# A change to a kernel

A Trainium2 kernel in Tile for eight cores. Each change is traced through the code before it is run; then its result is given, and at the end why.

## The inputs

From the reference program:

~~~python
kernel_name = 'mk_sandwich_d1_jaxref_r8_81556a'
~~~

The reference program's inputs, by name, type and shape, before any split over the cores:

~~~text
L0_attn_hidden_states: bfloat16 [8, 256, 512]
L0_attn_w_in: bfloat16 [1284, 512]
L0_attn_conv_w: bfloat16 [768, 4]
L0_attn_conv_b: bfloat16 [768]
L0_attn_A_log: bfloat16 [4]
L0_attn_D: bfloat16 [4]
L0_attn_dt_bias: bfloat16 [4]
L0_attn_w_out: bfloat16 [512, 512]
L0_attn_ln1_w: bfloat16 [512]
L0_attn_ln2_w: bfloat16 [512]
L0_attn_gate_w: bfloat16 [1792, 512]
L0_attn_up_w: bfloat16 [1792, 512]
L0_attn_down_w: bfloat16 [512, 1792]
L0_ffn_W_up: bfloat16 [512, 512]
L0_ffn_gate_w: bfloat16 [4, 512]
L0_ffn_expert_bias: bfloat16 [4]
L0_ffn_lora_A: bfloat16 [4, 8, 512]
L0_ffn_lora_B: bfloat16 [4, 512, 8]
~~~

## The kernel

This version passes the check below.

~~~python
import math
from contextlib import ExitStack
from concourse import mybir
F32 = mybir.dt.float32
BF = mybir.dt.bfloat16
H16 = mybir.dt.float16
AF = mybir.ActivationFunctionType
OP = mybir.AluOpType
ET = mybir.EngineType
GROUPS = [list(range(8))]
EPS = 1e-5
DT_SCALE = 2.0 ** -8
Y_SCALE = 2.0 ** -7
O_SCALE = 2.0 ** -15
EPS_O = EPS * O_SCALE * O_SCALE
def input_shard_spec():
    a = ("core_a", "core_b", "hbm")
    return {
        "L0_attn_hidden_states": (a, None, None),
        "L0_attn_w_out": (a, None),
        "L0_attn_gate_w": (a, None),
        "L0_attn_up_w": (a, None),
        "L0_attn_down_w": (a, None),
        "L0_ffn_W_up": (a, None),
    }
def kernel(tc, ins, outs):
    nc = tc.nc
    V, S, T, G = nc.vector, nc.scalar, nc.tensor, nc.gpsimd
    A = lambda n: ins["L0_attn_" + n]
    F = lambda n: ins["L0_ffn_" + n]
    out = outs[0]
    fl = lambda t: t.rearrange("p h q -> p (h q)")
    def bcast(ap, n):
        return ap.unsqueeze(2).broadcast_to([ap.shape[0], ap.shape[1], n])
    def mid(ap, n):
        return ap.unsqueeze(1).broadcast_to([ap.shape[0], n, ap.shape[1]])
    with (
        tc.sbuf_pool(name="const", bufs=1) as cp,
        tc.sbuf_pool(name="work", bufs=2) as wp,
        tc.psum_pool(name="tp", bufs=2) as tpp,
        tc.psum_pool(name="mm", bufs=4) as mmp,
        tc.psum_pool(name="po", bufs=1) as pop,
        tc.manual_schedule(engines={ET.PE, ET.DVE, ET.Activation, ET.Pool, ET.SP}),
        ExitStack() as es,
    ):
        def ctile(shape, dt, name):
            return cp.tile(shape, dt, name=name, tag=name)
        def wtile(shape, dt, name):
            return wp.tile(shape, dt, name=name, tag=name)
        def xt(i):
            return pop.tile([128, 1024], BF, name=f"po{i}", tag=f"po{i}")
        def mm():
            return mmp.tile([128, 512], F32, name="mm", tag="mm")
        def ob_psum(c):
            return pop.tile([128, 512], F32, name=f"po{c}", tag=f"po{c}")
        def mmb():
            return mmp.tile([128, 1024], BF, name="mm", tag="mm")
        def tp(dt):
            return tpp.tile([128, 512 if dt == F32 else 1024], dt, name="tp", tag="tp")
        x = ctile([128, 2, 512], BF, "x")
        wn = ctile([128, 10, 512], BF, "wn")
        gn = ctile([112, 2, 512], BF, "gn")
        un = ctile([112, 2, 512], BF, "un")
        won = ctile([128, 512], BF, "won")
        dn = ctile([128, 8, 112], BF, "dn")
        sm = ctile([40, 512], BF, "sm")
        lnv = ctile([8, 128], BF, "lnv")
        cwn = ctile([6, 128, 4], BF, "cwn")
        cbn = ctile([6, 128], BF, "cbn")
        vec4 = ctile([128, 4, 4], BF, "vec4")
        lbn = ctile([128, 4, 32], BF, "lbn")
        win = A("w_in")
        xin = A("hidden_states")[0, :, :]
        dsh = A("down_w")[:, :].rearrange("o (r t c) -> t o r c", r=8, t=2)
        L = nc.sync.dma_start
        for c in range(2):
            L(out=x[:, c, :], in_=xin[c * 128:(c + 1) * 128, :])
        L(out=wn[:, 4:6, :], in_=win[512:768, :].rearrange("(b p) d -> p b d", p=128))
        L(out=sm[0:4, :], in_=win[1280:1284, :])
        L(out=wn[:, 6:8, :], in_=win[768:1024, :].rearrange("(b p) d -> p b d", p=128))
        L(out=wn[:, 8:10, :], in_=win[1024:1280, :].rearrange("(b p) d -> p b d", p=128))
        L(out=gn[:], in_=A("gate_w")[:, :].rearrange("(t p) d -> p t d", p=112))
        L(out=un[:], in_=A("up_w")[:, :].rearrange("(t p) d -> p t d", p=112))
        L(out=won[0:64, :], in_=A("w_out")[:, :])
        L(out=won[64:128, :], in_=F("W_up")[:, :])
        L(out=wn[:, 0:4, :], in_=win[0:512, :].rearrange("(b p) d -> p b d", p=128))
        L(out=dn[0:64], in_=dsh[0])
        L(out=dn[64:128], in_=dsh[1])
        L(out=vec4[:, 2, :], in_=A("D")[:].partition_broadcast(128))
        L(out=sm[4:8, :], in_=F("gate_w")[:, :])
        L(out=sm[8:40, :], in_=F("lora_A")[:, :, :].rearrange("e r h -> (e r) h"))
        L(out=lbn[:], in_=F("lora_B")[:, :, :].rearrange("e (p a) r -> p e (a r)", p=128))
        L(out=vec4[:, 3, :], in_=F("expert_bias")[:].partition_broadcast(128))
        idb = ctile([128, 128], BF, "idb")
        idh = ctile([128, 128], H16, "idh")
        ids = ctile([128, 128], BF, "ids")
        tri = ctile([128, 128], BF, "tri")
        m1 = ctile([128, 128], BF, "m1")
        ones = ctile([128, 256], BF, "ones")
        idf = ctile([128, 128], F32, "idf")
        half = ctile([128, 1], F32, "half")
        mhalf = ctile([128, 2], F32, "mhalf")
        epsx = ctile([128, 2], F32, "epsx")
        epso = ctile([128, 1], F32, "epso")
        two4 = ctile([128, 4], F32, "two4")
        xp = ctile([128, 6, 259], H16, "xp")
        econ = ctile([128, 4], F32, "econ")
        ebf = ctile([128, 4], F32, "ebf")
        warm = ctile([128, 1], F32, "warm")
        def diag(t, val):
            G.memset(t[:], 0.0)
            G.affine_select(out=t[:], in_=t[:], compare_op=OP.not_equal, fill=val, base=0, pattern=[[-1, 128]], channel_multiplier=1)
        V.memset(ones[:], 1.0)
        V.memset(warm[:], 1.0)
        V.memset(mhalf[:], -0.5)
        V.memset(half[:], 0.5)
        V.memset(two4[:], 2.0)
        V.memset(econ[:], math.e)
        V.memset(epsx[:, 0:1], EPS)
        V.memset(epsx[:, 1:2], EPS * EPS)
        V.memset(epso[:], EPS_O)
        V.memset(xp[:, :, 0:3], 0.0)
        G.dma_start(out=lnv[0:4, :], in_=A("ln1_w")[:].rearrange("(a p) -> a p", p=128))
        G.dma_start(out=cwn[:], in_=A("conv_w")[:, :].rearrange("(a p) k -> a p k", p=128))
        G.dma_start(out=vec4[:, 1, :], in_=A("A_log")[:].partition_broadcast(128))
        G.dma_start(out=vec4[:, 0, :], in_=A("dt_bias")[:].partition_broadcast(128))
        diag(idb, 1.0)
        diag(idh, 1.0)
        G.dma_start(out=cbn[:], in_=A("conv_b")[:].rearrange("(a p) -> a p", p=128))
        G.dma_start(out=lnv[4:8, :], in_=A("ln2_w")[:].rearrange("(a p) -> a p", p=128))
        S.activation(warm[:], warm[:], AF.Sqrt)
        def dummies(n):
            pw_ = tp(F32)
            for i in range(n):
                T.matmul(pw_[:, 0:256], lhsT=ones[:, 0:128], rhs=ones[:, 0:256], start=True, stop=True)
        def rstd(dst, src):
            G.tensor_tensor(out=dst, in0=src, in1=mhalf[:, 0:src.shape[1]], op=OP.pow)
        dummies(15)
        woT = ctile([128, 8, 4, 64], BF, "woT")
        wuT = ctile([128, 8, 4, 64], BF, "wuT")
        guT = [ctile([128, 8, 8, 112], BF, f"guT{t}") for t in range(2)]
        dT = [ctile([128, 8, 7, 64], BF, f"dT{t}") for t in range(2)]
        allo = [ctile([128, 8, 512], BF, f"allo{c}") for c in range(2)]
        cc = es.enter_context(tc.collective(
            replica_groups=GROUPS, shared_outs=[woT[:], wuT[:], guT[0][:], guT[1][:], dT[0][:], dT[1][:], allo[0][:], allo[1][:]], sems=8))
        def send(n, o, i, pat):
            inc = cc.remote_dma_broadcast_einops(o[:], i[:], remote_sem=cc.sems[n], repeat=pat)
            return lambda: cc.wait_inc(cc.sems[n], inc, acquire=[o[:]])
        wiT = ctile([128, 10, 4, 128], BF, "wiT")
        def win_t(bs, p):
            for j, b in enumerate(bs):
                for k in range(4):
                    T.transpose(p[:, (j * 4 + k) * 128:(j * 4 + k + 1) * 128], wn[:, b, k * 128:(k + 1) * 128], idb[:])
            return p
        def win_e(p, bs, eng):
            eng(wiT[:, bs[0]:bs[-1] + 1].rearrange("p b k m -> p (b k m)"), p[:, 0:len(bs) * 512])
        h0 = ctile([128, 2, 512], H16, "h0")
        xm = ctile([128, 2, 512], H16, "xm")
        h1n = ctile([128, 2, 512], H16, "h1n")
        hT = ctile([128, 4, 256], H16, "hT")
        lnT = ctile([128, 8], F32, "lnT")
        cwT = ctile([128, 6, 4], F32, "cwT")
        cbT = ctile([128, 6], F32, "cbT")
        sT = ctile([128, 4, 40], BF, "sT")
        av = ctile([128, 4], F32, "av")
        mvx = [ctile([128, 2], F32, f"mvx{c}") for c in range(2)]
        vex = [ctile([128, 1], F32, f"vex{c}") for c in range(2)]
        sdx = [ctile([128, 2], F32, f"sdx{c}") for c in range(2)]
        rsx = [ctile([128, 2], F32, f"rsx{c}") for c in range(2)]
        for c in range(2):
            st = wtile([128, 6], F32, "bst")
            V.bn_stats(out=st[:], in_=x[:, c, :])
            V.bn_aggr(out=mvx[c][:], in_=st[:])
            S.activation(sdx[c][:, 1:2], mvx[c][:, 1:2], AF.Sqrt, bias=epsx[:, 1:2], scale=1.0 + EPS)
            S.activation(sdx[c][:, 0:1], mvx[c][:, 1:2], AF.Sqrt, bias=epsx[:, 0:1])
        G.memset(tri[:], 1.0)
        G.affine_select(out=tri[:], in_=tri[:], compare_op=OP.is_ge, fill=0.0, base=0, pattern=[[1, 128]], channel_multiplier=-1)
        G.memset(m1[:], 1.0)
        G.affine_select(out=m1[:], in_=m1[:], compare_op=OP.is_gt, fill=0.0, base=0, pattern=[[-1, 128]], channel_multiplier=1)
        G.tensor_tensor(out=av[:], in0=econ[:], in1=vec4[:, 1, :], op=OP.pow)
        p = mmb()
        T.transpose(p[:, 0:4], lnv[0:4, :], idb[0:4, 0:4])
        for k in range(4):
            T.transpose(p[:, 64 + k * 4:64 + (k + 1) * 4], sm[0:4, k * 128:(k + 1) * 128], idb[0:4, 0:4])
        for k in range(4):
            T.transpose(p[:, 16 + k * 6:16 + (k + 1) * 6], cwn[:, :, k], idb[0:6, 0:6])
        for c in range(2):
            V.reciprocal(out=rsx[c][:], in_=sdx[c][:])
            V.tensor_scalar(out=h1n[:, c, :], in0=x[:, c, :], scalar1=mvx[c][:, 0:1], scalar2=rsx[c][:, 1:2], op0=OP.subtract, op1=OP.mult)
        V.tensor_copy(lnT[:, 0:4], p[:, 0:4])
        V.tensor_copy(cwT[:].rearrange("p b k -> p k b"), p[:, 16:40].rearrange("p (k b) -> p k b", k=4))
        cdg = ctile([128, 4, 4, 128], BF, "cdg")
        def conv_diag(b0):
            G.affine_select(
                out=cdg[:, b0:b0 + 2].rearrange("p b k m -> p (b k) m"),
                in_=bcast(cwT[:, b0:b0 + 2].rearrange("p b k -> p (b k)"), 128),
                compare_op=OP.is_equal, fill=0.0, base=0, pattern=[[0, 8], [-1, 128]], channel_multiplier=1)
        conv_diag(0)
        p45 = win_t((4, 5), xt(0))
        win_e(p45, (4, 5), S.copy)
        S.activation(warm[:], warm[:], AF.Softplus)
        for c in range(2):
            ph = tp(H16)
            for k in range(4):
                T.transpose(ph[:, k * 128:(k + 1) * 128], h1n[:, c, k * 128:(k + 1) * 128], idh[:])
            V.tensor_tensor(
                out=hT[:, :, c * 128:(c + 1) * 128],
                in0=ph[:, 0:512].rearrange("p (k t) -> p k t", k=4),
                in1=bcast(lnT[:, 0:4], 128), op=OP.mult)
            if c == 0:
                V.tensor_copy(sT[:, :, 0:4], p[:, 64:80].rearrange("p (k f) -> p k f", k=4))
                p67 = win_t((6, 7), xt(1))
        win_e(p67, (6, 7), V.tensor_copy)
        p89 = win_t((8, 9), xt(0))
        pd = mm()
        for c in range(2):
            for k in range(4):
                T.matmul(pd[:, c * 4:c * 4 + 4], lhsT=hT[:, k, c * 128:(c + 1) * 128], rhs=sT[:, k, 0:4], start=k == 0, stop=k == 3)
        u = ctile([128, 8], F32, "u")
        dt = ctile([128, 8], F32, "dt")
        a = ctile([128, 8], F32, "a")
        ahb = ctile([128, 8], BF, "ahb")
        al = ctile([128, 8], F32, "al")
        alb = ctile([128, 8], BF, "alb")
        dts = ctile([128, 8], F32, "dts")
        by2 = lambda t: t.rearrange("p (c h) -> p c h", c=2)
        V.tensor_tensor(out=by2(u[:]), in0=by2(pd[:, 0:8]), in1=mid(vec4[:, 0, :], 2), op=OP.add)
        S.activation(dt[:], u[:], AF.Softplus)
        win_e(p89, (8, 9), V.tensor_copy)
        V.scalar_tensor_tensor(out=by2(a[:]), in0=by2(dt[:]), scalar=-1.0, in1=mid(av[:], 2), op0=OP.mult, op1=OP.mult)
        V.tensor_copy(ahb[:], a[:])
        V.tensor_scalar(out=dts[:], in0=dt[:], scalar1=DT_SCALE, scalar2=None, op0=OP.mult)
        V.tensor_tensor(out=al[:], in0=a[:], in1=ahb[:], op=OP.subtract)
        V.tensor_copy(alb[:], al[:])
        rhi = ctile([128, 8, 128], BF, "rhi")
        rlo = ctile([128, 8, 128], BF, "rlo")
        for c in range(2):
            h4 = slice(c * 4, c * 4 + 4)
            G.affine_select(out=rhi[:, h4], in_=bcast(ahb[:, h4], 128), compare_op=OP.is_ge, fill=0.0, base=0, pattern=[[0, 4], [1, 128]], channel_multiplier=-1)
            V.tensor_tensor(out=rlo[:, h4], in0=mid(tri[:], 4), in1=bcast(al[:, h4], 128), op=OP.mult)
        conv_diag(2)
        def inproj(b0):
            pz = mm()
            for j in range(2):
                for k in range(4):
                    T.matmul(pz[:, j * 256:(j + 1) * 256], lhsT=wiT[:, b0 + j, k, :], rhs=hT[:, k, :], start=k == 0, stop=k == 3)
            return pz
        def xp_e(pz, b0, eng):
            eng(xp[:, b0:b0 + 2, 3:259], pz[:].rearrange("p (j t) -> p j t", j=2))
        mwo = ctile([128, 4, 64], BF, "mwo")
        mwu = ctile([128, 4, 64], BF, "mwu")
        mgu = [ctile([128, 8, 112], BF, f"mgu{t}") for t in range(2)]
        md = [ctile([128, 7, 64], BF, f"md{t}") for t in range(2)]
        def gu_t(t):
            p = tp(BF)
            for m, w in enumerate((gn, un)):
                for k in range(4):
                    j = m * 4 + k
                    T.transpose(p[:, j * 112:(j + 1) * 112], w[:, t, k * 128:(k + 1) * 128], idb[0:112, 0:112])
            return p
        pz0 = inproj(4)
        xp_e(pz0, 0, S.copy)
        S.activation(warm[:], warm[:], AF.Exp)
        pgu0 = gu_t(0)
        V.tensor_copy(mgu[0][:].rearrange("p j c -> p (j c)"), pgu0[:, 0:896])
        pz1 = inproj(6)
        xp_e(pz1, 2, S.copy)
        pwo = tp(BF)
        for k in range(4):
            T.transpose(pwo[:, k * 128:(k + 1) * 128], won[:, k * 128:(k + 1) * 128], idb[:])
        T.transpose(pwo[:, 512:520], lnv[:], idb[0:8, 0:8])
        T.transpose(pwo[:, 520:526], cbn[:], idb[0:6, 0:6])
        pv = pwo[:, 0:512].rearrange("p (k m c) -> p k m c", k=4, m=2)
        V.tensor_copy(mwo[:], pv[:, :, 0, :])
        V.tensor_copy(mwu[:], pv[:, :, 1, :])
        V.tensor_copy(lnT[:, 4:8], pwo[:, 516:520])
        V.tensor_copy(cbT[:], pwo[:, 520:526])
        pz2 = inproj(8)
        xp_e(pz2, 4, S.copy)
        waits = [send(0, woT, mwo, "R p k c -> S p R k c"), send(1, guT[0], mgu[0], "R p j c -> S p j R c")]
        p01 = win_t((0, 1), xt(1))
        win_e(p01, (0, 1), V.tensor_copy)
        cva = ctile([128, 2, 256], F32, "cva")
        for k in range(4):
            for j in range(2):
                b = 4 + j
                if k == 0:
                    V.tensor_scalar(out=cva[:, j], in0=xp[:, b, 0:256], scalar1=cwT[:, b, 0:1], scalar2=None, op0=OP.mult)
                    continue
                V.scalar_tensor_tensor(out=cva[:, j], in0=xp[:, b, k:k + 256], scalar=cwT[:, b, k:k + 1], in1=cva[:, j], op0=OP.mult, op1=OP.add)
        edt = ctile([128, 2, 4, 128], F32, "edt")
        ebc = ctile([128, 4, 128], F32, "ebc")
        wdec = ctile([128, 4], F32, "wdec")
        pD = [mm(), mm()]
        for c in range(2):
            T.matmul(pD[c][:], lhsT=m1[:], rhs=fl(rhi[:, c * 4:c * 4 + 4]), start=True, stop=False)
            T.matmul(pD[c][:], lhsT=m1[:], rhs=fl(rlo[:, c * 4:c * 4 + 4]), start=False, stop=True)
            S.activation(fl(edt[:, c]), pD[c][:], AF.Exp)
            G.affine_select(out=edt[:, c], in_=edt[:, c], compare_op=OP.is_ge, fill=0.0, base=0, pattern=[[0, 4], [1, 128]], channel_multiplier=-1)
        pC = mm()
        T.matmul(pC[:], lhsT=ones[:, 0:128], rhs=fl(rhi[:, 4:8]), start=True, stop=False)
        T.matmul(pC[:], lhsT=ones[:, 0:128], rhs=fl(rlo[:, 4:8]), start=False, stop=True)
        pw = mm()
        T.matmul(pw[:, 0:4], lhsT=m1[:], rhs=ahb[:, 0:4], start=True, stop=False)
        T.matmul(pw[:, 0:4], lhsT=m1[:], rhs=alb[:, 0:4], start=False, stop=True)
        S.activation(fl(ebc[:]), pC[:], AF.Exp)
        S.activation(wdec[:], pw[:, 0:4], AF.Exp)
        S.activation(warm[:], warm[:], AF.Silu)
        p23 = win_t((2, 3), xt(0))
        win_e(p23, (2, 3), V.tensor_copy)
        for c in range(2):
            V.tensor_tensor(out=edt[:, c], in0=edt[:, c], in1=bcast(dts[:, c * 4:c * 4 + 4], 128), op=OP.mult)
        V.tensor_tensor(out=wdec[:], in0=wdec[:], in1=dts[:, 0:4], op=OP.mult)
        ddg = ctile([128, 4, 128], BF, "ddg")
        dsc = ctile([128, 4], F32, "dsc")
        V.tensor_scalar(out=dsc[:], in0=vec4[:, 2, :], scalar1=DT_SCALE, scalar2=None, op0=OP.mult)
        G.affine_select(out=ddg[:], in_=bcast(dsc[:], 128), compare_op=OP.is_equal, fill=0.0, base=0, pattern=[[0, 4], [-1, 128]], channel_multiplier=1)
        diag(ids, O_SCALE)
        diag(idf, 1.0)
        lbc = ctile([128, 4, 4, 8], BF, "lbc")
        G.tensor_copy(lbc[:], lbn[:].rearrange("p e (a r) -> p a e r", a=4))
        G.tensor_copy(ebf[:], vec4[:, 3, :])
        xc = ctile([128, 6, 256], H16, "xc")
        def conv(b0):
            pz = mm()
            for j in range(2):
                b = b0 + j
                for k in range(4):
                    T.matmul(pz[:, j * 256:(j + 1) * 256], lhsT=cdg[:, b, k, :], rhs=xp[:, b, k:k + 256], start=k == 0, stop=k == 3)
            return pz
        def conv_e(pz, b0):
            for j in range(2):
                S.activation(xc[:, b0 + j, :], pz[:, j * 256:(j + 1) * 256], AF.Silu, bias=cbT[:, b0 + j:b0 + j + 1])
        for b0 in (0, 2):
            conv_e(conv(b0), b0)
        for j in range(2):
            S.activation(xc[:, 4 + j, :], cva[:, j], AF.Silu, bias=cbT[:, 4 + j:5 + j])
        tk = ctile([128, 3, 128], H16, "tk")
        sz = ctile([128, 4, 256], H16, "sz")
        y16 = ctile([128, 4, 256], H16, "y16")
        xs = ctile([128, 4, 128], H16, "xs")
        sts = ctile([128, 4, 128], H16, "sts")
        ce = ctile([128, 4, 128], H16, "ce")
        att = [ctile([128, 512], H16, f"att{c}") for c in range(2)]
        csl = [slice(c * 128, (c + 1) * 128) for c in range(2)]
        def att_mm(c):
            pa = mm()
            T.matmul(pa[:], lhsT=xc[:, 1, csl[c]], rhs=xc[:, 2:6, csl[c]], start=True, stop=True)
            V.tensor_tensor(out=att[c][:], in0=pa[:], in1=fl(edt[:, c]), op=OP.mult)
        def z_mm(b0):
            pz = inproj(b0)
            S.activation(sz[:, b0:b0 + 2, :], pz[:].rearrange("p (j t) -> p j t", j=2), AF.Silu)
        def y_out(c, py):
            V.scalar_tensor_tensor(out=y16[:, :, csl[c]], in0=py[:].rearrange("p (h q) -> p h q", h=4), scalar=Y_SCALE, in1=sz[:, :, csl[c]], op0=OP.mult, op1=OP.mult)
        def outproj_h0(c):
            po = ob_psum(c)
            T.matmul(po[:], lhsT=ids[:], rhs=h0[:, c, :], start=True, stop=False)
            return po
        def outproj(c, po):
            for h in range(4):
                T.matmul(po[:], lhsT=y16[:, h, csl[c]], rhs=woT[:, :, h, :], start=False, stop=h == 3)
        for c in range(2):
            V.tensor_scalar(out=h0[:, c, :], in0=x[:, c, :], scalar1=mvx[c][:, 0:1], scalar2=rsx[c][:, 0:1], op0=OP.subtract, op1=OP.mult)
        ptk = tp(H16)
        T.transpose(ptk[:, 0:128], xc[:, 0, 0:128], idh[:])
        T.transpose(ptk[:, 128:256], xc[:, 0, 128:256], idh[:])
        T.transpose(ptk[:, 256:384], xc[:, 1, 0:128], idh[:])
        V.tensor_copy(tk[:], ptk[:, 0:384].rearrange("p (j t) -> p j t", j=3))
        z_mm(0)
        for h in range(4):
            V.tensor_scalar(out=xs[:, h, :], in0=tk[:, 0, :], scalar1=wdec[:, h:h + 1], scalar2=None, op0=OP.mult)
        att_mm(0)
        att_mm(1)
        z_mm(2)
        ps = mm()
        T.matmul(ps[:], lhsT=tk[:, 2, :], rhs=fl(xs[:]), start=True, stop=True)
        S.copy(fl(sts[:]), ps[:])
        py0 = mm()
        T.matmul(py0[:], lhsT=tk[:, 0, :], rhs=fl(ddg[:]), start=True, stop=False)
        T.matmul(py0[:], lhsT=tk[:, 0, :], rhs=att[0][:], start=False, stop=True)
        y_out(0, py0)
        V.tensor_tensor(out=ce[:], in0=xc[:, 2:6, 128:256], in1=ebc[:], op=OP.mult)
        po0 = outproj_h0(0)
        pgu1 = gu_t(1)
        waits[0]()
        outproj(0, po0)
        V.tensor_copy(mgu[1][:].rearrange("p j c -> p (j c)"), pgu1[:, 0:896])
        waits.append(send(2, guT[1], mgu[1], "R p j c -> S p j R c"))
        py1 = mm()
        T.matmul(py1[:], lhsT=tk[:, 1, :], rhs=fl(ddg[:]), start=True, stop=False)
        T.matmul(py1[:], lhsT=tk[:, 1, :], rhs=att[1][:], start=False, stop=False)
        for h in range(4):
            T.matmul(py1[:, h * 128:(h + 1) * 128], lhsT=sts[:, h, :], rhs=ce[:, h, :], start=False, stop=h == 3)
        def rms_sq(c, po):
            sq = wtile([128, 512], F32, "sq")
            ss = wtile([128, 1], F32, "ss")
            S.activation(sq[:], po[:], AF.Square, accum_out=ss[:])
            ms = wtile([128, 1], F32, "ms")
            V.tensor_scalar(out=ms[:], in0=ss[:], scalar1=1.0 / 512, scalar2=EPS_O, op0=OP.mult, op1=OP.add)
            r2 = wtile([128, 1], F32, "r2")
            rstd(r2[:], ms[:])
            return r2
        def rms_h2(po, r2):
            h2 = wtile([128, 512], H16, "h2")
            S.activation(h2[:], po[:], AF.Copy, scale=r2[:])
            return h2
        def h2t(c, h2):
            p = tp(H16)
            for k in range(4):
                T.transpose(p[:, k * 128:(k + 1) * 128], h2[:, k * 128:(k + 1) * 128], idh[:])
            t = ctile([128, 4, 128], H16, f"h2T{c}")
            V.tensor_tensor(out=t[:], in0=p[:, 0:512].rearrange("p (k t) -> p k t", k=4), in1=bcast(lnT[:, 4:8], 128), op=OP.mult)
            return t
        r2_0 = rms_sq(0, po0)
        y_out(1, py1)
        po1 = outproj_h0(1)
        dnf = dn[:].rearrange("p r c -> p (r c)")
        pdn = tp(BF)
        for j in range(7):
            T.transpose(pdn[:, j * 128:(j + 1) * 128], dnf[:, j * 128:(j + 1) * 128], idb[:])
        pv = pdn[:, 0:896].rearrange("p (j t c) -> p j t c", j=7, t=2)
        V.tensor_copy(md[0][:], pv[:, :, 0, :])
        V.tensor_copy(md[1][:], pv[:, :, 1, :])
        waits.append(send(3, dT[0], md[0], "R p j c -> S p R j c"))
        waits.append(send(4, dT[1], md[1], "R p j c -> S p R j c"))
        waits.append(send(5, wuT, mwu, "R p k c -> S p R k c"))
        h2_0 = rms_h2(po0, r2_0)
        h2T = [h2t(0, h2_0), None]
        outproj(1, po1)
        h2_1 = rms_h2(po1, rms_sq(1, po1))
        pos = [po0, po1]
        for w in waits[1:]:
            w()
        def gu_mm(c, t, b0, n, m):
            gf = guT[t][:].rearrange("p j r c -> p j (r c)")
            pp = mm()
            for j in range(n):
                b = b0 + j
                for k in range(4):
                    T.matmul(pp[:, j * 128:(j + 1) * 128], lhsT=gf[:, m * 4 + k, b * 128:(b + 1) * 128], rhs=h2T[c][:, k, :], start=k == 0, stop=k == 3)
            return pp
        def gate_e(pg, n):
            sg = wp.tile([128, 512], BF, name="sg", tag="sg")
            S.activation(sg[:, 0:n * 128], pg[:, 0:n * 128], AF.Silu)
            return sg
        def act_e(sg, pu, n):
            act = wp.tile([128, 4, 128], BF, name="act", tag="act", bufs=5)
            V.scalar_tensor_tensor(out=act[:, 0:n, :].rearrange("p j t -> p (j t)"), in0=sg[:, 0:n * 128], scalar=O_SCALE, in1=pu[:, 0:n * 128], op0=OP.mult, op1=OP.mult)
            return act
        def dn_mm(c, act, t, b0, n, last):
            for j in range(n):
                T.matmul(pos[c][:], lhsT=act[:, j, :], rhs=dT[t][:, :, b0 + j, :], start=False, stop=last and j == n - 1, skip_group_check=True)
        obs = [ctile([128, 512], BF, f"ob{c}") for c in range(2)]
        lbT = ctile([32, 512], BF, "lbT")
        def small_weights_a():
            p = tp(BF)
            for k in range(4):
                T.transpose(p[:, k * 40:(k + 1) * 40], sm[:, k * 128:(k + 1) * 128], idb[0:40, 0:40])
            S.copy(sT[:, :, 4:40], p[:, 0:160].rearrange("p (k f) -> p k f", k=4)[:, :, 4:40])
        def small_weights_b():
            p = mmb()
            for q in range(4):
                T.transpose(p[0:32, q * 128:(q + 1) * 128], lbc[:, q].rearrange("p e r -> p (e r)"), idb[:])
            S.copy(lbT[:].rearrange("e (p a) -> e a p", a=4), p[0:32, 0:512].rearrange("e (a p) -> e a p", a=4))
        def inv_sd(var, eps, quick):
            r = wtile([128, 1], F32, "r1")
            sd = wtile([128, 1], F32, "ve1")
            if quick:
                S.activation(sd[:], var, AF.Sqrt, bias=eps)
            else:
                V.tensor_tensor(out=sd[:], in0=var, in1=eps, op=OP.add)
                rstd(r[:], sd[:])
            return r, sd
        class Last:
            def __init__(self, c, quick):
                self.c, self.quick, self.po = c, quick, pos[c]
            def stats(self):
                st = wtile([128, 6], F32, "bst")
                self.mv = wtile([128, 2], F32, "bmv")
                V.bn_stats(out=st[:], in_=self.po[:])
                V.bn_aggr(out=self.mv[:], in_=st[:])
                self.r, self.sd = inv_sd(self.mv[:, 1:2], epso[:], self.quick)
            def cov(self):
                junk = wtile([128, 512], F32, "junk")
                self.cv = wtile([128, 1], F32, "cov")
                V.scalar_tensor_tensor(out=junk[:], in0=self.po[:], scalar=2.0 / 512, in1=xm[:, self.c, :], op0=OP.mult, op1=OP.mult, accum_out=self.cv[:])
            def norm(self):
                if self.quick:
                    V.reciprocal(out=self.r[:], in_=self.sd[:])
                self.dd = wtile([128, 512], H16, "dd")
                V.tensor_scalar(out=self.dd[:], in0=self.po[:], scalar1=self.mv[:, 0:1], scalar2=self.r[:], op0=OP.subtract, op1=OP.mult)
            def var(self):
                t1 = wtile([128, 1], F32, "t1")
                V.scalar_tensor_tensor(out=t1[:], in0=self.mv[:, 1:2], scalar=self.r[:], in1=self.cv[:], op0=OP.mult, op1=OP.add)
                self.v1 = wtile([128, 1], F32, "v1")
                V.scalar_tensor_tensor(out=self.v1[:], in0=t1[:], scalar=self.r[:], in1=vex[self.c][:], op0=OP.mult, op1=OP.add)
                self.sd = wtile([128, 1], F32, "sd")
                if self.quick:
                    S.activation(self.sd[:], self.v1[:], AF.Sqrt)
                else:
                    G.tensor_tensor(out=self.sd[:], in0=self.v1[:], in1=half[:], op=OP.pow)
            def x1(self):
                self.xn = wtile([128, 512], F32, "x1")
                G.tensor_tensor(out=self.xn[:], in0=self.dd[:], in1=x[:, self.c, :], op=OP.add)
            def diag_sd(self):
                self.dsd = wtile([128, 128], F32, "dsd")
                V.tensor_scalar(out=self.dsd[:], in0=idf[:], scalar1=self.sd[:], scalar2=None, op0=OP.mult)
                self.e3 = wtile([128, 1], F32, "e3")
                V.tensor_scalar(out=self.e3[:], in0=self.v1[:], scalar1=EPS, scalar2=None, op0=OP.mult)
            def px(self):
                self.pxt = [tp(F32), tp(F32)]
                for k in range(4):
                    ks = slice(k * 128, (k + 1) * 128)
                    o = self.pxt[k // 2][:, (k % 2) * 128:(k % 2) * 128 + 128]
                    T.matmul(o, lhsT=xm[:, self.c, ks], rhs=idh[:], start=True, stop=False)
                    T.matmul(o, lhsT=self.dd[:, ks], rhs=idh[:], start=False, stop=True)
            def xT(self):
                t = [wtile([128, 2, 128], H16, f"xT{i}") for i in range(2)]
                S.copy(fl(t[0][:]), self.pxt[0][:, 0:256])
                (V.tensor_copy if self.quick else S.copy)(fl(t[1][:]), self.pxt[1][:, 0:256])
                self.xt = [t[k // 2][:, k % 2, :] for k in range(4)]
            def pl(self):
                self.plt = tp(F32)
                for k in range(4):
                    T.matmul(self.plt[:, 0:36], lhsT=self.xt[k], rhs=sT[:, k, 4:40], start=k == 0, stop=k == 3)
                T.matmul(self.plt[:, 0:4], lhsT=self.dsd[:], rhs=ebf[:], start=False, stop=True, skip_group_check=True)
            def pf(self, q):
                if q == 0:
                    self.pft = [ob_psum(self.c), None]
                else:
                    self.pft[1] = mm()
                for k in range(4):
                    T.matmul(self.pft[q][:, 0:256], lhsT=self.xt[k], rhs=wuT[:, 4 * q:4 * q + 4, k, :], start=k == 0, stop=False)
            def pick(self):
                pl = self.plt
                mx = wtile([128, 1], F32, "mx")
                V.reduce_max(out=mx[:], in_=pl[:, 0:4], axis=mybir.AxisListType.X)
                eq = wtile([128, 4], F32, "eq")
                V.tensor_scalar(out=eq[:], in0=pl[:, 0:4], scalar1=mx[:, 0:1], scalar2=None, op0=OP.is_equal)
                cum = wtile([128, 4], F32, "cum")
                V.tensor_tensor_scan(out=cum[:], data0=two4[:], data1=eq[:], initial=0.0, op0=OP.mult, op1=OP.add)
                self.zm = wtile([128, 32], H16, "zm")
                V.scalar_tensor_tensor(out=self.zm[:].rearrange("p (e r) -> p e r", e=4), in0=bcast(cum[:], 8), scalar=1.0, in1=pl[:, 4:36].rearrange("p (e r) -> p e r", e=4), op0=OP.is_equal, op1=OP.mult)
            def zT(self):
                p = tp(H16)
                T.transpose(p[0:32, 0:128], self.zm[:], idh[:])
                self.zt = wtile([32, 128], H16, "zT")
                V.tensor_copy(self.zt[:], p[0:32, 0:128])
            def lora(self):
                for q in range(2):
                    T.matmul(self.pft[q][:, 0:256], lhsT=self.zt[:], rhs=lbT[:, q * 256:(q + 1) * 256], start=False, stop=True)
            def ln(self):
                st = wtile([128, 2, 6], F32, "bst2")
                self.mv = wtile([128, 2], F32, "bmv")
                for q in range(2):
                    V.bn_stats(out=st[:, q, :], in_=self.pft[q][:, 0:256])
                V.bn_aggr(out=self.mv[:], in_=st[:])
                self.r, self.sd = inv_sd(self.mv[:, 1:2], self.e3[:], self.quick)
                if self.quick:
                    V.reciprocal(out=self.r[:], in_=self.sd[:])
            def scale(self):
                self.nbr = wtile([128, 1], F32, "nbr")
                V.scalar_tensor_tensor(out=self.nbr[:], in0=self.mv[:, 0:1], scalar=-1.0, in1=self.r[:], op0=OP.mult, op1=OP.mult)
                self.nf = nf = [wtile([128, 256], F32, f"nf{q}") for q in range(2)]
                S.activation(nf[0][:], self.pft[0][:, 0:256], AF.Identity, bias=self.nbr[:], scale=self.r[:])
                V.tensor_scalar(out=nf[1][:], in0=self.pft[1][:, 0:256], scalar1=self.mv[:, 0:1], scalar2=self.r[:], op0=OP.subtract, op1=OP.mult)
            def out(self, q):
                qs = slice(q * 256, (q + 1) * 256)
                V.tensor_tensor(out=obs[self.c][:, qs], in0=self.nf[q][:], in1=self.xn[:, qs], op=OP.add)
        sp = [(0, 0, 4), (0, 4, 3), (1, 0, 4), (1, 4, 3)]
        acts = []
        small_weights_a()
        small_weights_b()
        for i, (t, b0, n) in enumerate(sp):
            sg = gate_e(gu_mm(0, t, b0, n, 0), n)
            acts.append(act_e(sg, gu_mm(0, t, b0, n, 1), n))
            if i == 0:
                h2T[1] = h2t(1, h2_1)
            if i == 2:
                for c in range(2):
                    V.tensor_scalar(out=xm[:, c, :], in0=x[:, c, :], scalar1=mvx[c][:, 0:1], scalar2=None, op0=OP.subtract)
                    V.tensor_scalar(out=vex[c][:], in0=mvx[c][:, 1:2], scalar1=EPS, scalar2=None, op0=OP.add)
        for i, (t, b0, n) in enumerate(sp):
            dn_mm(0, acts[i], t, b0, n, i == 3)
        sp1 = [(0, 0, 4), (0, 4, 3), (1, 0, 3), (1, 3, 2), (1, 5, 2)]
        A0, A1 = Last(0, False), Last(1, True)
        acts = [None] * 5
        def g(i):
            t, b0, n = sp1[i]
            return gate_e(gu_mm(1, t, b0, n, 0), n)
        def u(i, sg):
            t, b0, n = sp1[i]
            return sg, gu_mm(1, t, b0, n, 1), n
        def d(i):
            t, b0, n = sp1[i]
            dn_mm(1, acts[i], t, b0, n, i == 4)
        A0.stats()
        s0 = g(0)
        u0 = u(0, s0)
        A0.norm()
        A0.x1()
        acts[0] = act_e(*u0)
        A0.cov()
        s1 = g(1)
        A0.px()
        A0.xT()
        A0.var()
        u1 = u(1, s1)
        acts[1] = act_e(*u1)
        d(0)
        A0.diag_sd()
        s2 = g(2)
        A0.pl()
        A0.pf(0)
        A0.pick()
        u2 = u(2, s2)
        A0.zT()
        acts[2] = act_e(*u2)
        A0.pf(1)
        d(1)
        s3 = g(3)
        A0.lora()
        u3 = u(3, s3)
        A0.ln()
        acts[3] = act_e(*u3)
        d(2)
        A0.scale()
        s4 = g(4)
        u4 = u(4, s4)
        A0.out(1)
        acts[4] = act_e(*u4)
        A0.out(0)
        d(3)
        d(4)
        S.activation(warm[:], warm[:], AF.Sqrt)
        def fsend(c):
            return send(6 + c, allo[c], obs[c], "R p f -> S p R f")
        def store(c):
            nc.sync.dma_start(out=out[:, c * 128:(c + 1) * 128, :].rearrange("r p d -> p r d"), in_=allo[c][:])
        fsend(0)()
        store(0)
        A1.stats()
        A1.cov()
        A1.norm()
        dm = mm()
        for i in range(20):
            T.matmul(dm[:, 0:256], lhsT=ones[:, 0:128], rhs=ones[:, 0:256], start=True, stop=True)
        A1.px()
        A1.var()
        A1.xT()
        A1.diag_sd()
        A1.x1()
        for i in range(4):
            T.matmul(dm[:, 0:256], lhsT=ones[:, 0:128], rhs=ones[:, 0:256], start=True, stop=True)
        A1.pl()
        A1.pf(0)
        A1.pick()
        A1.zT()
        A1.pf(1)
        A1.lora()
        A1.ln()
        A1.scale()
        A1.out(1)
        A1.out(0)
        fsend(1)()
        store(1)
~~~

## The check

Each version is built for the chip and then run in the instruction-level simulator with its race detector on. The run must end, and the outputs must be finite and agree with the reference within bounds. A version can fail by a data race, a semaphore race, a deadlock, NaN or inf, wrong values, a read of memory that it has not written, or a refusal by the build. The simulator fills memory that was never written with NaN and refuses most reads of bytes that still belong to an earlier tile. Tile gives a tile its slot at its first write; tiles of one tag take their slots in the order in which the code first writes them, while other ready work may be reordered; a deadlock over slots is found when the kernel is built.

## Change 1, to the kernel above

~~~diff
--- before.py
+++ after.py
@@ -1,6 +1,9 @@
 import math
 from contextlib import ExitStack
 from concourse import mybir
+from concourse.kernels.custom_comms.operand import get_peer_info
+from concourse.libnrt import PhysicalAddress
+from concourse.replica_groups import logical_to_physical_core_id
 F32 = mybir.dt.float32
 BF = mybir.dt.bfloat16
 H16 = mybir.dt.float16
@@ -634,11 +637,21 @@
         d(4)
         S.activation(warm[:], warm[:], AF.Sqrt)
         def fsend(c):
-            return send(6 + c, allo[c], obs[c], "R p f -> S p R f")
-        def store(c):
-            nc.sync.dma_start(out=out[:, c * 128:(c + 1) * 128, :].rearrange("r p d -> p r d"), in_=allo[c][:])
-        fsend(0)()
-        store(0)
+            rows = slice(c * 128, (c + 1) * 128)
+            nc.sync.dma_start(out=out[0, rows, :], in_=obs[c][:])
+            for arm in tc.SwitchCoreId([ET.Pool]):
+                rank = arm.logical % 8
+                place = [PhysicalAddress.from_phys(logical_to_physical_core_id(arm.logical - rank + r, arm.node_id_4), node_id=arm.node_id_4) for r in range(8)]
+                if rank:
+                    peer = get_peer_info(arm.pa, place[0])
+                    cc.remote_dma(
+                        allo[c][:, rank, :], obs[c][:], remote_sem=cc.sems[6 + c],
+                        pid=peer.peer_pid, routing_id=peer.peer_routing_id, dma_engine_mask=peer.peer_dma_mask)
+                else:
+                    inc = sum(get_peer_info(place[r], place[0]).peer_dma_mask.bit_count() for r in range(1, 8))
+                    cc.wait_inc(cc.sems[6 + c], inc, acquire=[allo[c][:]])
+                    G.dma_start(out=out[1:8, rows, :].rearrange("r p d -> p r d"), in_=allo[c][:, 1:8, :])
+        fsend(0)
         A1.stats()
         A1.cov()
         A1.norm()
@@ -662,5 +675,4 @@
         A1.scale()
         A1.out(1)
         A1.out(0)
-        fsend(1)()
-        store(1)
+        fsend(1)
~~~

### Trace

1. The hunks, in order.
   - Imports: three names are added (`get_peer_info`, `PhysicalAddress`, `logical_to_physical_core_id`). No buffer is touched.
   - `fsend(c)`: the broadcast of `obs[c]` into `allo[c]` on `cc.sems[6 + c]` goes, and so does `store(c)` on the SP queue. In their place come an SP store of `obs[c]` to `out[0, rows, :]` and a Pool-only switch over cores. Ranks 1 to 7 issue one `cc.remote_dma` into `allo[c][:, rank, :]`. Rank 0 waits on `cc.sems[6 + c]` and stores `allo[c][:, 1:8, :]` to `out[1:8, rows, :]` from Pool.
   - The two call sites: `fsend(0)()` with `store(0)` becomes `fsend(0)`, and `fsend(1)()` with `store(1)` becomes `fsend(1)`.
   - No PSUM bank, pool tag or tile shape changes.

2. Shapes. `obs[c]` is [128, 512] BF. `allo[c]` is [128, 8, 512] BF, so `allo[c][:, rank, :]` is [128, 512], which matches. The SP store writes `out[0, rows, :]`, with rows 0:128 for c = 0 and 128:256 for c = 1, also [128, 512]. The Pool store has `out[1:8, rows, :].rearrange("r p d -> p r d")`, [128, 7, 512], against `allo[c][:, 1:8, :]`, [128, 7, 512]. The old store took the same kind of view with 8 in place of 7. Both inner runs are contiguous, at 1 KiB. The SBUF partition stays in dim 0, as the Trainium skill's DMA page requires. There is no cast, so SP and Pool are both legal issuers.

3. Who fills `allo[0][:, 1:8, :]` on rank 0? Rank 1 writes index 1, rank 4 writes index 4, rank 7 writes index 7. Each of the seven slices has exactly one writer, and they are disjoint. Index 0 is never written by this change, and the load side `1:8` does not read it. The acquire names the whole `allo[c]`, but an acquire is not a read of index 0. No unwritten byte of `allo` reaches rank 0's store.

4. Semaphore count. A sender gives `dma_engine_mask=peer.peer_dma_mask` from `get_peer_info(arm.pa, place[0])`. The receiver sums `get_peer_info(place[r], place[0]).peer_dma_mask.bit_count()` for r = 1..7. For rank 3, `place[3]` is logical `arm.logical - 0 + 3` as rank 0 computes it, which is rank 3's own position, so the two calls have the same source and target. If every mask had 16 bits, the wait would be 7 x 16 = 112, and seven full transfers give 112. A partial set cannot reach the total, because the sum is exactly all increments. That a remote DMA posts one increment per engine in the mask agrees with the Trainium skill's DMA page, where each participating engine's last descriptor posts +1 after its data. The exact body of `cc.remote_dma` is left out.

5. Can another increment meet that wait? `cc.sems[0]` to `[5]` serve the earlier sends 0 to 5, and 6 and 7 serve c = 0 and c = 1. With `sems=8` the indices 6 and 7 exist. Only rank 0's copies are incremented, and only rank 0 waits there. Ranks 1 to 7 do not receive on them. There is one wait per semaphore, and nothing is added afterwards.

6. Source ordering. `obs[0]` is written by `A0.out(1)` and `A0.out(0)` on DVE before `fsend(0)`. Two readers follow: the SP DMA and the Pool remote DMA. Two reads do not conflict, and nothing writes `obs[0]` again (its tag is `ob0`, bufs=1). The read sits inside a switch arm, and Tile tracks the access there. `obs[1]` is the same with `A1.out`.

7. Could rank 0's wait stall Pool into a cycle? After `fsend(0)`, Pool has `A1.x1()`, whose `G.tensor_tensor` stands behind the wait on rank 0. The wait needs ranks 1 to 7 to finish their c = 0 work. Do those ranks need anything from rank 0 after that point? Sends 0 to 5 were all issued earlier in code, and their waits ran in `for w in waits[1:]`. A rank's c = 0 transfer depends only on those. Ranks 1 to 7 have no `cc.wait_inc` in `fsend`. For c = 1, `A1.out` on rank 0 needs `x1`, which runs after the c = 0 wait, and no peer waits for rank 0's c = 1. The chain ends. The cost is only that Pool on rank 0, and what waits for it there, may be late.

8. Is the target ready when a peer writes? `allo[0]` and `allo[1]` stay in `shared_outs`, each has a single slot of its own tag, and neither has an earlier writer or reader. No stale reader remains on rank 0. The ready handshake inside `cc` is left out.

9. DRAM overlap. On rank 0, SP writes `out[0, rows]` and Pool writes `out[1:8, rows]`. The planes are disjoint, and c = 0 and c = 1 use disjoint rows. No pair of writes overlaps, provided each core has its own `out`. The earlier code had every core write all eight planes with no order between cores, which fits private copies.

10. What do ranks 1 to 7 hold in `out`? Rank 3 writes its own `obs` to `out[0]` and nothing to `out[1:8]`. The earlier code filled all eight planes on every core. The question is whether the check reads the other cores' copies. If it does, planes 1 to 7 are NaN there, and plane 0 holds rank 3's rows in place of rank 0's. No printed line states which core's output is compared. `input_shard_spec` covers inputs only, and the output is one full tensor. The rank-0 gather makes sense only where one core's copy is read, but intent does not settle it. This remains the deciding unknown.

11. Builder hazards. The arm loop uses `tc.SwitchCoreId([ET.Pool])`. Its bodies hold a remote DMA, a wait and a Pool DMA, all issuable from Pool. `manual_schedule` includes `ET.Pool`. The list `place` is built at build time from `arm.logical` and `arm.node_id_4`. `rank` is a Python integer per arm, so `allo[c][:, rank, :]` is a static index. The signatures of the imported helpers are left out, and no printed line contradicts them.

12. Removed waits. `fsend(0)()` on every core performed `wait_inc` for `sems[6]`, and its producer, the broadcast, goes with it. No orphan wait is left, and no consumer of `allo` remains on ranks 1 to 7.

13. Weighing. On rank 0 every plane is filled: plane 0 from `obs`, planes 1 to 7 after a wait whose total equals all increments. No race, cycle or illegal operand was found there. The riskiest new access is Pool's read of `allo[c][:, 1:8, :]`, closed by `cc.wait_inc(cc.sems[6 + c], inc, acquire=[allo[c][:]])`. The one large exposure is NaN in the copies of ranks 1 to 7 if those are compared. The forecast leans narrowly to a pass, with NaN as the alternative.

Verdict before the run: it passes the check (chance of passing: 54 in 100).

### Result

The version passed the check.

## Why change 1 passed

A near version read memory that it had not written, or went out of bounds:

~~~text
concourse.bass_interp.WorkerFailure: Worker process crashed during simulation: 2 (exit code 1), 3 (exit code 1), 4 (exit code 1), 6 (exit code 1), 7 (exit code 1), 8 (exit code 1)
Worker 2 raised RuntimeError: Attempt to read data for sbuf tensor allo0_204 (id: 40) accessed memory that's uninitialized
(The other workers' errors are in this exception's `raised`, and on stderr.)
~~~

From that version to this one:

~~~diff
--- before.py
+++ after.py
@@ -638,4 +638,6 @@
         S.activation(warm[:], warm[:], AF.Sqrt)
         def fsend(c):
+            rows = slice(c * 128, (c + 1) * 128)
+            nc.sync.dma_start(out=out[0, rows, :], in_=obs[c][:])
             for arm in tc.SwitchCoreId([ET.Pool]):
                 rank = arm.logical % 8
@@ -649,10 +651,6 @@
                     inc = sum(get_peer_info(place[r], place[0]).peer_dma_mask.bit_count() for r in range(1, 8))
                     cc.wait_inc(cc.sems[6 + c], inc, acquire=[allo[c][:]])
-        def store(c):
-            rows = slice(c * 128, (c + 1) * 128)
-            nc.sync.dma_start(out=out[0, rows, :], in_=obs[c][:])
-            nc.sync.dma_start(out=out[1:8, rows, :].rearrange("r p d -> p r d"), in_=allo[c][:, 1:8, :])
+                    G.dma_start(out=out[1:8, rows, :].rearrange("r p d -> p r d"), in_=allo[c][:, 1:8, :])
         fsend(0)
-        store(0)
         A1.stats()
         A1.cov()
@@ -679,3 +677,2 @@
         A1.out(0)
         fsend(1)
-        store(1)
~~~

The easiest place to break is who reads `allo[c][:, 1:8, :]`. Only rank 0 receives remote rows; ranks 1 to 7 send theirs and get nothing. The line that keeps it right is `G.dma_start(out=out[1:8, rows, :].rearrange("r p d -> p r d"), in_=allo[c][:, 1:8, :])`, which stands in the `else:` arm. Only rank 0 runs it, and there `cc.wait_inc(cc.sems[6 + c], inc, acquire=[allo[c][:]])` makes this later read wait for the seven senders' total. The call itself holds no engine; the read in the same arm waits for that arm's count.

In the near version `store(c)` stood after the switch, so every core issued the read of `allo[c][:, 1:8, :]`. On a sending core nobody had written those bytes. The message fits: workers 2, 3, 4, 6, 7 and 8 crashed, and worker 2 names `allo0_204`, the `allo[0]` tile, as uninitialized. Waiting longer could not help a core that receives nothing.

The other half, `out[0, rows, :]` from `obs[c]`, is safe on all cores because `A0.out` and `A1.out` write `obs` locally. The rule comes from the message and the check's stated refusal of unwritten reads.

On a chip. No chip run of this version is shown, and a pass in the simulator leaves that open.

The trace in hindsight. The forecast was right. Step 3 decides it, though it speaks of rank 0 only and does not say that the arm keeps the other cores from reading; step 12 adds "no consumer of `allo` remains on ranks 1 to 7", which is true.

Step 7 is right that `G.tensor_tensor` stands behind the wait on rank 0, though `cc.wait_inc` itself executes nothing by default. The wait belongs to the later read: `G.dma_start` stands before `A1.x1()` on the Pool queue, and by the Trainium skill's DMA page a DMA's semaphore wait happens on the issuing sequencer. Step 7 is false where it says that the waits of sends 0 to 5 "ran in `for w in waits[1:]`": that loop covers sends 1 to 5, send 0 has its own `waits[0]()`, and these calls only declare counts. Its no-cycle conclusion survives.

Step 5 is false in "Only rank 0's copies are incremented, and only rank 0 waits there" and in "There is one wait per semaphore, and nothing is added afterwards". Where arms announce different totals, the join pads the smaller ones up to the largest, and every announced count is waited for again at the end of the kernel. No other remote increment meets rank 0's wait, so the conclusion of step 5 stands.

Step 4's total of 112 was conditional; the mask sizes are not printed. Steps 4, 8 and 11 rest on left-out helpers and the handshake. Step 10 left open what is compared on ranks 1 to 7; the pass shows that their incomplete `out` did not fail the check.

To carry over. When a broadcast becomes a gather to one core, check that every read of the receive buffer stands in the arm of the core that receives, after the `wait_inc` that acquires it.
